# A change to a kernel

A Trainium2 kernel in Tile. Each change is traced through the code before it is run; then its result is given, and at the end why.

## The inputs

From the reference program:

~~~python
kernel_name = 'mk_adaln_d2_jaxref_r8_933be4'
~~~

The reference program's inputs, by name, type and shape:

~~~text
L0_attn_x: float32 [4, 1024, 128]
L0_attn_Wq: float32 [128, 128]
L0_attn_bq: float32 [128]
L0_attn_Wk: float32 [128, 128]
L0_attn_bk: float32 [128]
L0_attn_Wv: float32 [128, 128]
L0_attn_bv: float32 [128]
L0_attn_Wo: float32 [128, 128]
L0_attn_bo: float32 [128]
L0_ffn_gate_w: float32 [16, 128]
L0_ffn_gate_bias: float32 [16]
L0_ffn_w1: float32 [16, 64, 128]
L0_ffn_w2: float32 [16, 128, 64]
L0_ffn_w3: float32 [16, 64, 128]
L0_ffn_ws1: float32 [64, 128]
L0_ffn_ws2: float32 [128, 64]
L0_ffn_ws3: float32 [64, 128]
L0_c: float32 [4, 128]
L0_wmod: float32 [128, 768]
L1_attn_w_qkv: float32 [384, 128]
L1_attn_w_out: float32 [128, 128]
L1_ffn_wqkv: float32 [2, 128, 1536]
L1_ffn_q_scale: float32 [2, 64]
L1_ffn_k_scale: float32 [2, 64]
L1_ffn_wo: float32 [2, 512, 128]
L1_ffn_ln_g: float32 [2, 128]
L1_ffn_ln_b: float32 [2, 128]
L1_ffn_w1: float32 [2, 128, 682]
L1_ffn_b1: float32 [2, 682]
L1_ffn_w2: float32 [2, 341, 128]
L1_ffn_b2: float32 [2, 128]
L1_c: float32 [4, 128]
L1_wmod: float32 [128, 768]
~~~

## The kernel

This version passes the check below. Parts that the changes do not touch are left out, as marked.

~~~python
from contextlib import ExitStack
import numpy as np
import concourse.bass as bass
import concourse.tile as tile
from concourse import mybir
from concourse._compat import with_exitstack
from concourse.masks import make_identity
F32 = mybir.dt.float32
BF16 = mybir.dt.bfloat16
AF = mybir.ActivationFunctionType
ALU = mybir.AluOpType
AX = mybir.AxisListType
PSUM = bass.MemoryType.PSUM
P = 128
B, N, D = 4, 1024, 128
NT = N // P
BLK = 512
NB = N // BLK
NEG = -1.0e30
H0 = 16
E, INTER, TOPK, NG, TOPG = 16, 64, 4, 4, 2
PREFIX = 16
HEADS, DH, DEPTH = 8, 64, 2
HID = 341
CH = (128, 128, 85)
V_BO, V_LG, V_LB, V_B1, V_B2, V_END = 0, 1, 3, 5, 17, 19
C1_END = 1360
R_BQ, R_BV, R_GB, R_QK, R_END = 0, 128, 256, 272, 272 + 2 * 2 * DH
@with_exitstack
def adaln_blocks(ctx: ExitStack, tc: tile.TileContext, a: dict, out: bass.AP):
    nc = tc.nc
    pe, act, dve, pool = nc.tensor, nc.scalar, nc.vector, nc.gpsimd
    cp = ctx.enter_context(tc.tile_pool(name="const", bufs=1))
    res = ctx.enter_context(tc.tile_pool(name="res", bufs=1))
    def const(name, shape, dtype=F32):
        return cp.tile(shape, dtype, tag=name, name=name)
    def const0(name, shape):
        return c0.tile(shape, F32, tag=name, name=name)
    def bc(ap, shape):
        return ap.unsqueeze(len(ap.shape)).to_broadcast(shape)
    hp = ctx.enter_context(tc.tile_pool(name="hT", bufs=1))
    both = ctx.enter_context(ExitStack())
    pre = both.enter_context(tc.tile_pool(name="pre", bufs=1, side="right"))
    ctx0 = ctx.enter_context(ExitStack())
    c0 = ctx0.enter_context(tc.tile_pool(name="const0", bufs=1))
    xp = ctx0.enter_context(tc.tile_pool(name="xin", bufs=4))
    xin = []
    def load_x(b):
        t = xp.tile([P, NT, D], F32, tag="xin", name=f"xin{b}")
        nc.sync.dma_start(out=t, in_=a["x"][b * N : (b + 1) * N, :].rearrange("(t p) d -> p t d", p=P))
        xin.append(t)
# ... lines 52 to 60 left out
    cols = const("cols", [P, V_END])
# ... lines 62 to 69 left out
    ident = const("ident", [P, P])
# ... lines 71 to 73 left out
    nhalf = const("nhalf", [P, 4])
    pool.memset(nhalf, -0.5)
    xT = [res.tile([P, N], F32, tag=f"xT{b}", name=f"xT{b}") for b in range(B)]
    mods = []
    with tc.tile_pool(name="modps", bufs=2, space=PSUM) as mp:
        sc = const("sc", [P, 2, B])
        act.activation(sc, cT, AF.Silu)
        for blk in range(2):
            ps = mp.tile([P, 6, B], F32, tag="mod", name=f"modps{blk}")
# ... lines 83 to 88 left out
            for j in (2, 5):
                sgn = cp.tile([P, B], F32, tag=f"sgn{blk}{j}", name=f"sgn{blk}{j}")
                dve.tensor_scalar(sgn, m[:, j, :], 0.0, 2.0, ALU.is_ge, ALU.mult)
                mag = cp.tile([P, B], F32, tag=f"mag{blk}{j}", name=f"mag{blk}{j}")
                dve.tensor_scalar(mag, m[:, j, :], -1.0, None, ALU.mult)
                dve.tensor_tensor(mag, mag, m[:, j, :], ALU.max)
                dve.tensor_scalar(mag, mag, 0.25, None, ALU.max)
                dve.scalar_tensor_tensor(m[:, j, :], sgn, -1.0, mag, ALU.add, ALU.mult)
            mods.append(m)
    def ln_in(tp, src, wp, name):
        if src is not None:
            for i in range(4):
                pe.transpose(tp[:, i, :], src[:, i * P : (i + 1) * P], ident)
        st = wp.tile([P, 4, 6], F32, tag="st", name=f"st_{name}")
        mv = wp.tile([P, 4, 2], F32, tag="mv", name=f"mv_{name}")
        for i in range(4):
            dve.bn_stats(st[:, i, :], tp[:, i, :])
        for i in range(4):
            dve.bn_aggr(mv[:, i, :], st[:, i, :])
        xh = wp.tile([P, 4, D], F32, tag="xh", name=f"xh_{name}")
        dve.tensor_tensor(xh, tp, mv[:, :, 0:1].to_broadcast([P, 4, D]), ALU.subtract)
        rv = wp.tile([P, 4, 1], F32, tag="rv", name=f"rv_{name}")
        pool.tensor_scalar(rv, mv[:, :, 1:2], 1e-5, None, ALU.add)
        pool.tensor_tensor(rv, rv, nhalf[:, 0:4].unsqueeze(2), ALU.pow)
        pool.tensor_tensor(xh, xh, rv.to_broadcast([P, 4, D]), ALU.mult)
        return xh
    def ln_out(tq, xh, dst, scale, bias):
        for i in range(4):
            pe.transpose(tq[:, i * P : (i + 1) * P], xh[:, i, :], ident)
        act.activation(dst, tq, AF.Identity, bias=bias, scale=scale)
    m = mods[0]
    hT = [hp.tile([P, N], F32, tag=f"hT{b}", name=f"hT{b}") for b in range(B)]
    wgate = const0("wgate", [P, E])
    nc.sync.dma_start(out=wgate, in_=a["wgate"])
    tri = const0("tri", [P, NG * NG])
    nc.sync.dma_start(out=tri, in_=a["tri"].partition_broadcast(P))
    w1 = const0("w1", [P, E * INTER])
    nc.sync.dma_start(out=w1, in_=a["w1"])
    w3 = const0("w3", [P, E * INTER])
    nc.sync.dma_start(out=w3, in_=a["w3"])
# ... lines 129 to 143 left out
    with tc.tile_pool(name="mkp", bufs=1) as wp:
        mk32 = wp.tile([P, 2 * P + 64], F32, tag="mk32", name="mk32")
        nc.sync.dma_start(out=mk32, in_=a["masks"])
        dve.tensor_copy(mk, mk32)
        c32 = wp.tile([P, C1_END], F32, tag="c32", name="c32")
# ... lines 149 to 157 left out
    KB = 32
    W3 = 3 * KB
    NC = N // KB
    NG8 = B * NT
    hm32, hm64 = hx[:, 0:32], hx[:, 32:96]
    ps = both.enter_context(tc.tile_pool(name="ps", bufs=1, space=PSUM))
    kept1 = {}
    odd = []
    def of(b):
        return odd[0] if b % 2 else pre
    def queries(b, k):
        s = slice(k * BLK, (k + 1) * BLK)
        if k == 0:
            kept1[b, "q"] = of(b).tile([P, N], F32, tag="q", name=f"q1_{b}")
        qp = ps.tile([P, BLK], F32, tag="m", name=f"qp_{b}_{k}")
        pe.matmul(qp, lhsT=wqkv1[:, 0, :], rhs=hT[b][:, s], start=True, stop=True)
        act.activation(kept1[b, "q"][:, s], qp, AF.Copy, scale=scale1)
    def keys(b, k):
        s = slice(k * BLK, (k + 1) * BLK)
        if k == 0:
            kept1[b, "kx"] = of(b).tile([P, NC, 4, KB], F32, tag="kx", name=f"kx_{b}")
            kept1[b, "kg"] = of(b).tile([P, H0, PREFIX], F32, tag="kg", name=f"kg_{b}")
            kept1[b, "nmt"] = of(b).tile([P, N + 2 * KB], BF16, tag="nmt", name=f"nmt_{b}")
            pool.memset(kept1[b, "nmt"][:, N:], 0.0)
        kx, kg = kept1[b, "kx"], kept1[b, "kg"]
        kp = ps.tile([P, BLK], F32, tag="m", name=f"kp_{b}_{k}")
        pe.matmul(kp, lhsT=wqkv1[:, 1, :], rhs=hT[b][:, s], start=True, stop=True)
        kt = pre.tile([P, BLK], F32, tag="k", name=f"k1_{b}_{k}", bufs=2)
# ... lines 186 to 196 left out
    def prefix_values(b):
        hr = pre.tile([P, 8, PREFIX], F32, tag="hrg", name=f"hrg_{b}", bufs=2)
        pool.tensor_copy(hr, hT[b][:, 0:PREFIX].unsqueeze(1).to_broadcast([P, 8, PREFIX]))
        vp = ps.tile([P, D], F32, tag="m", name=f"vgp_{b}")
        pe.matmul(vp, lhsT=hr.rearrange("p h k -> p (h k)"), rhs=wqkv1[:, 2, :], start=True, stop=True)
        vg = pre.tile([P, 2, 64], F32, tag="vg", name=f"vg_{b}", bufs=2)
        dve.tensor_tensor(vg, vp.rearrange("p (g c) -> p g c", g=2), hm64.unsqueeze(1).to_broadcast([P, 2, 64]), ALU.mult)
        kept1[b, "vg"] = vg
    def scores(b, t):
        nt = f"{b}_{t}"
        q1, kx, kg = kept1[b, "q"], kept1[b, "kx"], kept1[b, "kg"]
        S = [ps.tile([P, 512], F32, tag="s", name=f"s_{nt}_{j}", bufs=4) for j in range(4)]
# ... lines 209 to 226 left out
        mx = pre.tile([P, H0], F32, tag="mx", name=f"mx_{nt}", bufs=3)
        for j in range(4):
            dve.tensor_reduce(mx[:, 4 * j : 4 * j + 4], sv[j], AX.X, ALU.max, negate=True)
        nm = pre.tile([P, 4, 2, H0], BF16, tag="nm", name=f"nm_{nt}", bufs=3)
# ... lines 231 to 234 left out
    def maxima(b, t):
        nm, S = kept1[b, t, "nm"]
        tp = S[:, 448:512].bitcast(BF16)
        pe.transpose(tp, nm.rearrange("p r l h -> p (r l h)"), identb)
        act.copy(kept1[b, "nmt"][:, t * P : (t + 1) * P], tp)
# ... lines 240 to 242 left out
    with (
        tc.tile_pool(name="b0d", bufs=2, space=bass.MemoryType.DRAM) as dr,
        tc.tile_pool(name="b0c", bufs=1) as wc,
        tc.tile_pool(name="b0r", bufs=1) as wr,
        tc.tile_pool(name="b0b", bufs=2) as wb,
        tc.tile_pool(name="b0", bufs=3) as wp,
        tc.manual_schedule(engines={mybir.EngineType.PE}),
    ):
        kept = {}
        def mid(name, shape=(P, BLK)):
            return ps.tile(list(shape), F32, tag="t", name=name, bufs=2)
        def blk(k):
            return slice(k * BLK, (k + 1) * BLK)
        def norm0(b, k):
            kept[b, k, "xh"] = ln_in(xin[b][:, 4 * k : 4 * k + 4, :], None, wp, f"h0_{b}_{k}")
        def features(b, k):
            tp = mid(f"xtr_{b}_{k}")
            for i in range(4):
                pe.transpose(tp[:, i * P : (i + 1) * P], xin[b][:, 4 * k + i, :], ident)
            act.copy(xT[b][:, blk(k)], tp)
        def norm_in(b, k, nm):
            kept[b, k, "xh"] = ln_in(mid(f"in_{nm}_{b}_{k}", (P, 4, D)), xT[b][:, blk(k)], wp, f"{nm}_{b}_{k}")
        def norm_out(b, k, nm, mm, jscale, jbias):
            ln_out(mid(f"out_{nm}_{b}_{k}"), kept.pop((b, k, "xh")), hT[b][:, blk(k)], mm[:, jscale, b : b + 1], mm[:, jbias, b : b + 1])
        def qv(b, k, half):
            nm = f"{b}_{k}"
            if half == 0:
                q = kept[b, k, "q"] = wp.tile([P, 4, D], F32, tag="q", name=f"q_{nm}")
                v = kept[b, k, "v"] = wp.tile([P, 4, D + 1], F32, tag="v", name=f"v_{nm}")
# ... lines 272 to 283 left out
            red = wp.tile([P, 4 * H0], F32, tag="red", name=f"red_{nm}")
# ... lines 285 to 287 left out
            sm = wp.tile([P, 4 * H0], F32, tag="sm", name=f"sm_{nm}")
# ... lines 289 to 291 left out
            ek = kept[b, k, "ek"] = wp.tile([P, 4, D], F32, tag="ek", bufs=2, name=f"ek_{nm}")
            act.activation(ek, q, AF.Exp)
        def context(b, k):
            if k == 0:
                kept[b, "qT"] = wb.tile([P, N], F32, tag="qT", name=f"qT0_{b}")
                kept[b, "ctx"] = ps.tile([P, D + 1], F32, tag="m", name=f"ctx_{b}")
# ... lines 298 to 306 left out
            rs = wp.tile([P, 1], F32, tag="rs", name=f"rs_{b}")
            dve.reciprocal(rs, cps[:, D : D + 1])
            cx = kept[b, "cx"] = wp.tile([P, H0, 8], F32, tag="cx", name=f"cx_{b}")
            dve.tensor_scalar(cx, cps[:, 0:D].rearrange("p (h e) -> p h e", e=8), rs, s_attn, ALU.mult, ALU.mult)
            dve.tensor_tensor(cx, cx, bc(hm16, [P, H0, 8]), ALU.mult)
        def turn_context(b):
            tp = mid(f"cxtr_{b}")
            pe.transpose(tp[:, 0:P], kept[b, "cx"].rearrange("p h e -> p (h e)"), ident)
            kept[b, "cxT"] = wp.tile([P, D], F32, tag="cxT", name=f"cxT_{b}")
            act.copy(kept[b, "cxT"], tp[:, 0:P])
        def join_context(b):
            mps = mid(f"mps_{b}")
            pe.matmul(mps[:, 0:D], lhsT=kept[b, "cxT"], rhs=wo0, start=True, stop=True)
            kept[b, "mo"] = wp.tile([P, D], F32, tag="mo", name=f"mo_{b}")
            act.copy(kept[b, "mo"], mps[:, 0:D])
        def attended(b, k):
            ops = mid(f"o0_{b}_{k}")
            pe.matmul(ops, lhsT=kept[b, "mo"], rhs=kept[b, "qT"][:, blk(k)], start=True, stop=True)
            og = wp.tile([P, BLK], F32, tag="og", bufs=2, name=f"og_{b}_{k}")
            act.activation(og, ops, AF.Identity, bias=gabo[:, b : b + 1], scale=m[:, 2, b : b + 1])
            pool.tensor_tensor(xT[b][:, blk(k)], xT[b][:, blk(k)], og, ALU.add)
        def group_rank(gm, nm):
            shape = [P, NT, NG, NG]
            own, other = gm.unsqueeze(3).to_broadcast(shape), gm.unsqueeze(2).to_broadcast(shape)
            eq, gt = wr.tile(shape, F32, tag="geq", name=f"geq_{nm}"), wr.tile(shape, F32, tag="ggt", name=f"ggt_{nm}")
# ... lines 332 to 337 left out
            r = wr.tile([P, NT, NG], F32, tag="rank", name=f"rank_{nm}")
            dve.tensor_reduce(r, gt, AX.X, ALU.add)
            return r
        run_ = [wr.tile([P, NT, 8 + E], F32, tag=f"run{i}", name=f"run{i}") for i in range(3)]
        for x in run_:
            pool.memset(x[:, :, 0:8], 0.0)
        def route(b):
# ... lines 345 to 347 left out
            so = wr.tile([P, NT, E], F32, tag="so", name=f"so_{b}")
            act.activation(so, lg, AF.Sigmoid)
            sb = wr.tile([P, NT, E], F32, tag="sb", name=f"sb_{b}")
            dve.tensor_tensor(sb, so, rows[:, R_GB : R_GB + E].unsqueeze(1).to_broadcast([P, NT, E]), ALU.add)
            gm = wr.tile([P, NT, NG], F32, tag="gm", name=f"gm_{b}")
# ... lines 353 to 355 left out
            pen = wr.tile([P, NT, NG], F32, tag="pen", name=f"pen_{b}")
# ... lines 357 to 361 left out
            top = wr.tile([P, NT, 8], F32, tag="top", name=f"top_{b}")
# ... lines 363 to 368 left out
            n = wr.tile([P, NT, 1], F32, tag="above", name=f"above_{b}")
# ... lines 370 to 375 left out
            cb = kept[b, "comb"] = wr.tile([P, NT, E], F32, tag="comb", name=f"comb{b}", bufs=2)
            dve.tensor_tensor(cb, sb, so, ALU.mult)
        def spread(b, k):
            tp = mid(f"combtr_{b}_{k}")
            for i in range(4):
                pe.transpose(tp[0:E, i * P : (i + 1) * P], kept[b, "comb"][:, 4 * k + i, :], ident)
            ct = wb.tile([E, BLK], F32, tag="ct", name=f"ct_{b}_{k}")
            act.copy(ct, tp[0:E, :])
            cd = dr.tile([E, BLK], F32, tag="cd", name=f"cd_{b}_{k}")
            nc.sync.dma_start(out=cd, in_=ct)
            cw = kept[b, k, "cw"] = wc.tile([P, E // 2, BLK], F32, tag="cw", name=f"cw_{b}_{k}", bufs=2)
            for e in range(E):
                j = e % 2 * INTER
                nc.sync.dma_start(out=cw[j : j + INTER, e // 2, :], in_=cd[e : e + 1, :].partition_broadcast(INTER))
        def shared_hidden(b):
            hh = []
            for i in range(2):
                h = ps.tile([P, BLK], F32, tag="s", name=f"hs{i}_{b}", bufs=4)
                for k in range(NB):
                    pe.matmul(h[k * INTER : (k + 1) * INTER, :], lhsT=ws13[:, i, :], rhs=hT[b][:, blk(k)], start=True, stop=True)
                hh.append(h)
            u = wp.tile([P, BLK], F32, tag="u", name=f"us_{b}")
            act.activation(u, hh[0], AF.Silu)
            g = kept[b, "gs"] = wb.tile([P, BLK], F32, tag="gs", name=f"gs_{b}")
            dve.tensor_tensor(g, u, hh[1], ALU.mult)
        def hidden(b, k, c):
            nm = f"{b}_{k}_{c}"
            hh = []
            for w in (w1, w3):
                h = ps.tile([P, BLK], F32, tag="s", name=f"h_{nm}", bufs=4)
                pe.matmul(h, lhsT=w[:, c * P : (c + 1) * P], rhs=hT[b][:, blk(k)], start=True, stop=True)
                hh.append(h)
            u = wp.tile([P, BLK], F32, tag="u", name=f"u_{nm}")
            act.activation(u, hh[0], AF.Silu)
            pool.tensor_tensor(u, u, kept[b, k, "cw"][:, c, :], ALU.mult)
            g = kept[b, k, c, "g"] = wp.tile([P, BLK], F32, tag="g", name=f"g_{nm}")
            dve.tensor_tensor(g, u, hh[1], ALU.mult)
        def mixed(b, k, c):
            if c == 0:
                kept[b, "y"] = ps.tile([P, BLK], F32, tag="o", name=f"y_{b}_{k}")
                at = slice(k * INTER, (k + 1) * INTER)
                pe.matmul(kept[b, "y"], lhsT=ws2[at, :], rhs=kept[b, "gs"][at, :], start=True, stop=False)
            y = kept[b, "y"]
            pe.matmul(y, lhsT=w2[:, c, :], rhs=kept.pop((b, k, c, "g")), start=False, stop=(c == E // 2 - 1))
            if c == E // 2 - 1:
                dve.scalar_tensor_tensor(xT[b][:, blk(k)], y, m[:, 5, b : b + 1], xT[b][:, blk(k)], ALU.mult, ALU.add)
        rest = (lambda: None,)
        def first(b):
            r = [(norm0, b, 0), (features, b, 0), (norm0, b, 1), (norm_out, b, 0, "h0", m, 1, 0), (features, b, 1)]
            r += [(qv, b, 0, 0), (norm_out, b, 1, "h0", m, 1, 0), (qv, b, 0, 1), (qv, b, 1, 0), (qv, b, 1, 1)]
            return r + [rest, rest, (context, b, 0), rest, (context, b, 1)]
        def second(b):
            r = [(turn_context, b), (join_context, b), (attended, b, 0), (attended, b, 1)]
            r += [rest, (norm_in, b, 0, "h1"), (norm_in, b, 1, "h1"), rest, rest]
            r += [(norm_out, b, 0, "h1", m, 4, 3), (norm_out, b, 1, "h1", m, 4, 3)]
            return r + [(route, b)]
        def third(b):
            mm = mods[1]
            r = [(norm_in, b, k, "h2") for k in range(NB)]
            return r + [(norm_out, b, k, "h2", mm, 1, 0) for k in range(NB)]
        def run(steps):
            for f, *args in steps:
                f(*args)
        def braid(*chains):
            out = []
            for i in range(max(lag + len(c) for lag, c in chains)):
                for lag, c in chains:
                    out += c[max(0, i - lag) : max(0, i - lag + 1)]
            return out
        chain = first(0) + second(0)
        more = first(1) + first(2)
        run(braid((0, chain), (12, more[: len(chain) - 12])))
        more = more[len(chain) - 12 :]
# ... lines 449 to 483 left out
    c1 = ctx.enter_context(tc.tile_pool(name="const1", bufs=1))
    def const1(name, shape):
        return c1.tile(shape, F32, tag=name, name=name)
    wl = []
    for l in range(DEPTH):
# ... lines 489 to 492 left out
        for j, r in enumerate(CH):
            nc.sync.dma_start(out=w[3][:r, j, :], in_=a["mw2"][l][j * P : j * P + r, :])
        wl.append(w)
    abs_ = [const1(f"ab_{l}", [P, 2, NT, 2, DH]) for l in range(DEPTH)]
    hsp = ctx.enter_context(tc.tile_pool(name="hs", bufs=2))
    hs = {}
    def shift(key, b, lo, hi):
        h = hs[key] = hsp.tile([P, hi - lo], F32, tag=f"hs{hi - lo}", name="hs_" + "_".join(map(str, key)))
        nc.sync.dma_start(out=h[0:64, :], in_=hT[b][0:64, lo:hi])
        if lo == 0:
            pool.memset(h[64:128, 0:1], 0.0)
            nc.sync.dma_start(out=h[64:128, 1:], in_=hT[b][64:128, 0 : hi - 1])
        else:
            nc.sync.dma_start(out=h[64:128, :], in_=hT[b][64:128, lo - 1 : hi - 1])
    def rotary(tab, ab, l):
        here = tc.keep_in_program_order
        qk0 = R_QK + l * 2 * DH
        for w in range(2):
            for half in range(2):
                to, of = slice(32 * half, 32 * half + 32), qk0 + w * DH + 32 - 32 * half
                here(pool.tensor_tensor(
                    ab[:, 1, :, w, to], tab[:, 1, :, w, to], rows[:, of : of + 32].unsqueeze(1).to_broadcast([P, NT, 32]), ALU.mult
                ))
            of = qk0 + w * DH
            here(pool.tensor_tensor(
                ab[:, 0, :, w, :], tab[:, 0, :, w, :], rows[:, of : of + DH].unsqueeze(1).to_broadcast([P, NT, DH]), ALU.mult
            ))
        for i in range(2):
            here(pool.tensor_scalar(ab[:, i, :, 0, :], ab[:, i, :, 0, :], 8.0, None, ALU.mult))
    m = mods[1]
    with (
        tc.tile_pool(name="w6o", bufs=1) as wo6,
        tc.tile_pool(name="w6b", bufs=2) as wb,
        tc.tile_pool(name="w6", bufs=3) as wp,
        tc.manual_schedule(engines={mybir.EngineType.PE}),
    ):
        odd.append(wo6)
        tab = wb.tile([P, 2, NT, 2, DH], F32, tag="tab", name="tab", bufs=1)
        nc.sync.dma_start(out=tab, in_=a["tab"])
        def values(b, t):
            hr = wp.tile([P, 4, 4, KB], F32, tag="hr", name=f"hr_{b}_{t}")
            pool.tensor_copy(hr, hT[b][:, t * P : (t + 1) * P].rearrange("p (c k) -> p c k", k=KB).unsqueeze(2).to_broadcast([P, 4, 4, KB]))
            vp = ps.tile([P, 4, D], F32, tag="m", name=f"vp_{b}_{t}")
            for c in range(4):
                pe.matmul(vp[:, c, :], lhsT=hr[:, c].rearrange("p h k -> p (h k)"), rhs=wqkv1[:, 2, :], start=True, stop=True)
            v = wp.tile([P, 16, 32], F32, tag="vb", name=f"vb_{b}_{t}", bufs=4)
            dve.tensor_tensor(v, vp.rearrange("p c (j e) -> p (c j) e", e=32), hm32.unsqueeze(1).to_broadcast([P, 16, 32]), ALU.mult)
            kept1[b, t, "v"] = v
        def weights(b, t, js):
            nt = f"{b}_{t}"
            q1, kx, nmt = kept1[b, "q"], kept1[b, "kx"], kept1[b, "nmt"]
            T = {}
            for j in js:
                rw = slice(32 * j, 32 * j + 32)
                T[j] = ps.tile([P, 4, W3], F32, tag="t", name=f"t_{nt}_{j}", bufs=2)
# ... lines 548 to 560 left out
            for j in js:
                pt = wp.tile([P, 4, W3], F32, tag="pt", name=f"pt_{nt}_{j}", bufs=14)
                act.activation(pt, T[j], AF.Exp)
                kept1[b, t, "p", j] = pt
        def prefix(b, t):
            s = slice(t * P, (t + 1) * P)
            q1, kg, nmt = kept1[b, "q"], kept1[b, "kg"], kept1[b, "nmt"]
            G = kept1.pop("go", None)
            if G is None:
                G = ps.tile([P, 4, P], F32, tag="o", name=f"o_{b}_{t}_x")
            G = G[:, 2:4, :]
# ... lines 572 to 576 left out
            pg = wp.tile([P, 2, P], F32, tag="pg", name=f"pg_{b}_{t}")
            act.activation(pg, G, AF.Exp)
            kept1[b, t, "pg"] = pg
        def outputs(b, t):
            O = ps.tile([P, 4, P], F32, tag="o", name=f"o_{b}_{t}")
# ... lines 582 to 599 left out
            if t % 4 == 0:
                kept1[b, t // 4, "os"] = wb.tile([P, BLK], F32, tag="os", name=f"os_{b}_{t}")
            os = kept1[b, t // 4, "os"]
            rs = wp.tile([P, P], F32, tag="rs", name=f"rs_{b}_{t}")
            dve.reciprocal(rs, O[:, 1, :])
            dve.tensor_tensor(os[:, (t % 4) * P : (t % 4 + 1) * P], O[:, 0, :], rs, ALU.mult)
        def project_out(b, k):
            s = slice(k * BLK, (k + 1) * BLK)
            yp = ps.tile([P, BLK], F32, tag="m", name=f"y1_{b}_{k}")
            pe.matmul(yp, lhsT=wout1, rhs=kept1[b, k, "os"], start=True, stop=True)
            dve.scalar_tensor_tensor(xT[b][:, s], yp, mods[1][:, 2, b : b + 1], xT[b][:, s], ALU.mult, ALU.add)
        def tokens(b, k, nm):
            tp = ps.tile([P, BLK], F32, tag="m", name=f"in_{nm}_{b}_{k}")
            for i in range(4):
                pe.transpose(tp[:, i * P : (i + 1) * P], xT[b][:, k * BLK + i * P : k * BLK + (i + 1) * P], ident)
            xt = wb.tile([P, 4, D], F32, tag="xt", name=f"xt_{nm}_{b}_{k}", bufs=1)
            act.copy(xt.rearrange("p i d -> p (i d)"), tp)
            kept1[b, k, "xh"] = ln_in(xt, None, wb, f"{nm}_{b}_{k}")
        def normed(b, k, nm):
            j = 1 if nm == "h2" else 4
            tq = ps.tile([P, BLK], F32, tag="m", name=f"out_{nm}_{b}_{k}")
            ln_out(tq, kept1.pop((b, k, "xh")), hT[b][:, k * BLK : (k + 1) * BLK], m[:, j, b : b + 1], m[:, j - 1, b : b + 1])
            if k == NB - 1 and b < 2 and nm == "h3":
                shift((0, b), b, 0, N)
        def when(g, f, *args):
            if 0 <= g < NG8:
                f(*divmod(g, NT), *args)
# ... lines 627 to 653 left out
    yT = hT
    with (
        tc.tile_pool(name="p8s", bufs=2, space=PSUM) as pS,
        tc.tile_pool(name="p8m", bufs=6, space=PSUM) as pM,
        tc.tile_pool(name="w8b", bufs=2) as wb,
        tc.tile_pool(name="w8", bufs=3) as wp,
        tc.manual_schedule(engines={mybir.EngineType.PE}),
    ):
        kept = {}
        def project(l, b, t, w):
            nt = f"{l}_{b}_{t}_{w}"
            if w == 0:
                kept[l, b, t, "ss"] = wp.tile([P, 2, HEADS], F32, tag="ss", name=f"ss_{nt}", bufs=5)
            ps = pM.tile([P, BLK], F32, tag="mid", name=f"qk_{nt}")
            pe.matmul(ps, lhsT=hs[l, b][:, t * P : (t + 1) * P], rhs=wl[l][0][:, w, :], start=True, stop=True)
            ph = ps.rearrange("p (h e) -> p h e", e=DH)
            sq = wp.tile([P, HEADS, DH], F32, tag="sq", name=f"sq_{nt}", bufs=2)
            act.activation(sq, ph, AF.Square)
            co = wp.tile([P, HEADS, DH], F32, tag=f"co{w}", name=f"co_{nt}")
            dve.tensor_tensor(co, ph, abs_[l][:, 0, t, w, :].unsqueeze(1).to_broadcast([P, HEADS, DH]), ALU.mult)
            si = wp.tile([P, HEADS, DH], F32, tag="si", name=f"si_{nt}", bufs=2)
            ex = bass.AP(tensor=ps.tensor, offset=ps.offset + 32, ap=[ps.ap[0], [DH, HEADS], [-32, 2], [1, 32]])
            sn = abs_[l][:, 1, t, w, :].rearrange("p (i e) -> p i e", i=2).unsqueeze(1).to_broadcast([P, HEADS, 2, 32])
            dve.tensor_tensor(si.rearrange("p h (i e) -> p h i e", i=2), ex, sn, ALU.mult)
            ss = kept[l, b, t, "ss"]
            dve.tensor_reduce(ss[:, w, :], sq, AX.X, ALU.add)
            if w == 1:
                pool.tensor_scalar(ss, ss, 1.0e-24, None, ALU.max)
                pool.tensor_tensor(ss, ss, nhalf[:, 0:2].unsqueeze(2).to_broadcast([P, 2, HEADS]), ALU.pow)
            pool.tensor_tensor(co, co, si, ALU.add)
            if w == 1:
                pool.tensor_tensor(co, co, bc(ss[:, 1, :], [P, HEADS, DH]), ALU.mult)
            kept[l, b, t, "co", w] = co
        def turn(l, b, t, w):
            nt = f"{l}_{b}_{t}_{w}"
            co = kept.pop((l, b, t, "co", w)).rearrange("p h e -> p (h e)")
            tp = pM.tile([P, 4, P], F32, tag="mid", name=f"qktr_{nt}")
            for i in range(4):
                pe.transpose(tp[:, i, :], co[:, i * P : (i + 1) * P], ident)
            if w == 0:
                kept[l, b, t, "q"] = wp.tile([P, 4, P], F32, tag="qT", name=f"qT_{nt}")
                act.copy(kept[l, b, t, "q"], tp)
                return
            if t == 0:
                kept[l, b, "k"] = wb.tile([P, 4, 64 + N], F32, tag="kT", name=f"kT_{nt}", bufs=1)
                pool.memset(kept[l, b, "k"][:, :, 0:64], 0.0)
            dve.tensor_copy(kept[l, b, "k"][:, :, 64 + t * P : 64 + (t + 1) * P], tp)
        def values(l, b, t):
            nt = f"{l}_{b}_{t}"
            ps = pM.tile([P, BLK], F32, tag="mid", name=f"v_{nt}")
            pe.matmul(ps, lhsT=hs[l, b][:, t * P : (t + 1) * P], rhs=wl[l][0][:, 2, :], start=True, stop=True)
            v = wp.tile([P, HEADS, DH + 1], F32, tag="v", name=f"vs_{nt}")
            pool.memset(v[:, :, DH : DH + 1], 1.0)
            act.copy(v[:, :, 0:DH], ps.rearrange("p (h e) -> p h e", e=DH))
            ve = wp.tile([P, HEADS, DH + 1], F32, tag="ve", name=f"ve_{nt}")
# ... lines 709 to 714 left out
        def scores(l, b, t):
            nt = f"{l}_{b}_{t}"
            q, k = kept[l, b, t, "q"], kept[l, b, "k"]
            S = [pS.tile([P, 4, P], F32, tag="s", name=f"s_{nt}_{j}") for j in range(2)]
# ... lines 719 to 731 left out
            mx = wp.tile([P, 2, 4], F32, tag="mx", name=f"mx_{nt}")
# ... lines 733 to 736 left out
            for j in range(2):
                pr = wp.tile([P, 4, P], F32, tag="pr", name=f"pr_{nt}_{j}", bufs=4)
# ... lines 739 to 741 left out
        def flip(l, b, t, j):
            nt = f"{l}_{b}_{t}_{j}"
            pr = kept.pop((l, b, t, "pr", j))
            tp = pM.tile([P, 4, P], F32, tag="mid", name=f"ptr_{nt}")
            for c in range(4):
                pe.transpose(tp[:, c, :], pr[:, c, :], ident)
            pt = wp.tile([P, 4, P], F32, tag="pt", name=f"pt_{nt}", bufs=4)
            act.copy(pt, tp)
            kept[l, b, t, "pt", j] = pt
        def outputs(l, b, t, j):
            nt = f"{l}_{b}_{t}_{j}"
            pt = kept.pop((l, b, t, "pt", j))
            o = pM.tile([P, BLK], F32, tag="mid", name=f"o_{nt}")
# ... lines 755 to 759 left out
            rs = wp.tile([P, 4, 1], F32, tag="rs", name=f"rs_{nt}", bufs=4)
            dve.reciprocal(rs, o[:, :, DH : DH + 1])
            if j == 0:
                kept[l, b, t, "o"] = wp.tile([P, 4, 2, DH], F32, tag="on", name=f"on_{nt}", bufs=2)
            dve.tensor_tensor(kept[l, b, t, "o"][:, :, j, :], o[:, :, 0:DH], rs.to_broadcast([P, 4, DH]), ALU.mult)
        def back(l, b, t):
            nt = f"{l}_{b}_{t}"
            on = kept.pop((l, b, t, "o"))
            tp = pM.tile([P, 4, P], F32, tag="mid", name=f"otr_{nt}")
            for c in range(4):
                pe.transpose(tp[:, c, :], on[:, c, :, :].rearrange("p j e -> p (j e)"), ident)
            i = t % 4
            if i == 0:
                kept[l, b, t // 4, "os"] = wb.tile([P, 4, BLK], F32, tag="os", name=f"os_{nt}")
            act.copy(kept[l, b, t // 4, "os"][:, :, i * P : (i + 1) * P], tp)
        def project_out(l, b, k):
            s = slice(k * BLK, (k + 1) * BLK)
            os = kept[l, b, k, "os"]
            yp = pM.tile([P, BLK], F32, tag="mid", name=f"yp_{l}_{b}_{k}")
            for c in range(4):
                pe.matmul(yp, lhsT=wl[l][1][:, c, :], rhs=os[:, c, :], start=(c == 0), stop=(c == 3))
            dve.tensor_tensor(yT[b][:, s], yT[b][:, s], yp, ALU.add)
        def norm_in(b, k, src, key):
            tp = pM.tile([P, 4, D], F32, tag="mid", name=f"in_{key}_{b}_{k}")
            kept[key, b, k] = ln_in(tp, src, wp, f"{key}_{b}_{k}")
        def norm_out(b, k, dst, key, scale, bias):
            tq = pM.tile([P, BLK], F32, tag="mid", name=f"out_{key}_{b}_{k}")
            ln_out(tq, kept.pop((key, b, k)), dst, scale, bias)
        def after3(b, k, step):
            s = slice(k * BLK, (k + 1) * BLK)
            if step == 0:
                norm_in(b, k, xT[b][:, s], "h3")
            else:
                norm_out(b, k, yT[b][:, s], "h3", m[:, 4, b : b + 1], m[:, 3, b : b + 1])
        def mlp_shift(l, b, k):
            shift(("m", l, b, k), b, k * BLK, (k + 1) * BLK)
        def mlp_in(l, b, k):
            norm_in(b, k, hs["m", l, b, k], f"m{l}")
        def mlp_out(l, b, k):
            hn = kept["hn", b, k] = wp.tile([P, BLK], F32, tag="hn", name=f"hn{l}_{b}_{k}", bufs=2)
            norm_out(b, k, hn, f"m{l}", cols[:, V_LG + l : V_LG + l + 1], cols[:, V_LB + l : V_LB + l + 1])
        def mlp_gate(l, b, k):
            for j, r in enumerate(CH):
                nm = f"{l}_{b}_{k}_{j}"
                gp = pM.tile([P, BLK], F32, tag="mid", name=f"gm_{nm}")
                pe.matmul(gp[:r], lhsT=wl[l][2][:, HID + j * P : HID + j * P + r], rhs=kept["hn", b, k], start=True, stop=True)
                g = kept["ge", b, k, j] = wp.tile([P, BLK], F32, tag="ge", name=f"ge_{nm}")
                bg = V_B1 + 6 * l + 3 + j
                act.activation(g[:r], gp[:r], AF.Gelu, bias=cols[:r, bg : bg + 1])
        def mlp_up(l, b, k):
            for j, r in enumerate(CH):
                nm = f"{l}_{b}_{k}_{j}"
                ap = pM.tile([P, BLK], F32, tag="mid", name=f"a_{nm}")
                pe.matmul(ap[:r], lhsT=wl[l][2][:, j * P : j * P + r], rhs=kept["hn", b, k], start=True, stop=True)
                g, ba = kept["ge", b, k, j], V_B1 + 6 * l + j
                dve.scalar_tensor_tensor(g[:r], ap[:r], cols[:r, ba : ba + 1], g[:r], ALU.add, ALU.mult)
        def mlp_down(l, b, k):
            s = slice(k * BLK, (k + 1) * BLK)
            y = pM.tile([P, BLK], F32, tag="mid", name=f"ym{l}_{b}_{k}")
            for j, r in enumerate(CH):
                pe.matmul(y, lhsT=wl[l][3][:r, j, :], rhs=kept["ge", b, k, j][:r], start=(j == 0), stop=(j == 2))
            dve.scalar_tensor_tensor(yT[b][:, s], y, cols[:, V_B2 + l : V_B2 + l + 1], yT[b][:, s], ALU.add, ALU.add)
            if l == DEPTH - 1:
                dve.scalar_tensor_tensor(xT[b][:, s], yT[b][:, s], m[:, 5, b : b + 1], xT[b][:, s], ALU.mult, ALU.add)
        def write(b, k):
            tp = pM.tile([P, BLK], F32, tag="mid", name=f"otr_{b}_{k}")
            for i in range(4):
                pe.transpose(tp[:, i * P : (i + 1) * P], xT[b][:, k * BLK + i * P : k * BLK + (i + 1) * P], ident)
            o = wp.tile([P, 4, D], F32, tag="out", name=f"out_{b}_{k}", bufs=2)
            act.copy(o.rearrange("p t d -> p (t d)"), tp)
            r0 = b * N + k * BLK
            nc.sync.dma_start(out=out[r0 : r0 + BLK, :].rearrange("(t p) d -> p t d", p=P), in_=o)
        steps = {}
        def at(g, f, *args):
            steps.setdefault(g, []).append((f, args))
        last = B - 1
        for k in range(NB):
            at(k, after3, last, k, 0)
            at(2 + k, after3, last, k, 1)
        for l in range(DEPTH):
            for b in range(B):
                g = (l * B + b) * NT
                if (l, b) not in hs:
                    at(g - 4, shift, (l, b), b, 0, N)
                fast = l == DEPTH - 1 and b == last
                for k, f, later, sooner in (
                    (0, mlp_shift, 8, 7), (0, mlp_in, 9, 8), (0, mlp_out, 11, 9), (0, mlp_gate, 12, 9), (0, mlp_up, 13, 10),
                    (1, mlp_shift, 12, 11), (1, mlp_in, 13, 12), (0, mlp_down, 14, 12), (1, mlp_out, 15, 13),
                    (1, mlp_gate, 16, 13), (1, mlp_up, 17, 14), (1, mlp_down, 18, 15),
                ):
                    at(g + (sooner if fast else later), f, l, b, k)
                if l == DEPTH - 1:
                    at(g + (13 if fast else 16), write, b, 0)
                    at(g + (16 if fast else 20), write, b, 1)
        tiles = DEPTH * B * NT
        def when(g, f, *args):
            if 0 <= g < tiles:
                f(g // (B * NT), g // NT % B, g % NT, *args)
        for g in range(-2, tiles + 12):
# ... lines 859 to 872 left out
            f0 = g - 7 if g < tiles - 2 else g - 6
            if f0 % 4 == 0 and 0 <= f0 < tiles and g != tiles - 1:
                project_out(f0 // (B * NT), f0 // NT % B, f0 % NT // 4)
            for f, args in side[1:]:
                f(*args)
def _masks():
    p = np.arange(P)[:, None] % 64
    c = np.arange(P)[None, :]
    d = p - (c - 64)
    out = [p == c % 64, np.where((d >= 0) & (d <= 64), 0.0, NEG), np.full((P, 64), NEG)]
    return np.concatenate([x.astype(np.float32) for x in out], 1)
# ... lines 884 to 909 left out
def _own_head():
    p = np.arange(P)[:, None]
    return np.concatenate([p // n == np.arange(w)[None, :] // 8 for n, w in ((32, 32), (16, 64))], 1).astype(np.float32)
def _head_masks():
    p = np.arange(P)[:, None]
    parts = [p // 8 == np.arange(H0)[None, :], (p // 8) % 4 == np.arange(4)[None, :]]
    return np.concatenate(parts, 1).astype(np.float32)
def _tri():
    return (np.arange(NG)[None, :] < np.arange(NG)[:, None]).reshape(1, -1).astype(np.float32)
# ... lines 919 to 927 left out
    scale = base[None, :] ** power[:, None]
    scale = np.concatenate([scale, scale], -1)
# ... lines 930 to 938 left out
    cols = np.concatenate(
        [
            i["L0_attn_bo"].reshape(1, D),
            i["L1_ffn_ln_g"],
            i["L1_ffn_ln_b"],
            b1.reshape(DEPTH * 6, P),
# ... lines 945 to 982 left out
def kernel(**inputs):
# ... lines 984 to 987 left out
    aps = {
        k: nc.dram_tensor(f"in_{k}", list(v.shape), mybir.dt.from_np(v.dtype), kind="ExternalInput").ap() for k, v in arrays.items()
    }
    out = nc.dram_tensor("out_0", [B * N, D], F32, kind="ExternalOutput").ap()
# ... lines 992 to 996 left out
~~~

## The check

Each version is built for the chip and then run in the instruction-level simulator with its race detector on. The run must end, and the outputs must be finite and agree with the reference within bounds. A version can fail by a data race, a semaphore race, a deadlock, NaN or inf, wrong values, a read of memory that it has not written, or a refusal by the build. The simulator fills memory that was never written with NaN and refuses most reads of bytes that still belong to an earlier tile. Tile gives a tile its slot at its first write; tiles of one tag take their slots in the order in which the code first writes them, while other ready work may be reordered; a deadlock over slots is found when the kernel is built.

## Change 1, to the kernel above

~~~diff
--- before.py
+++ after.py
@@ -95,29 +95,32 @@
                 dve.tensor_scalar(mag, mag, 0.25, None, ALU.max)
                 dve.scalar_tensor_tensor(m[:, j, :], sgn, -1.0, mag, ALU.add, ALU.mult)
             mods.append(m)
-    def ln_in(tp, src, wp, name):
+    def ln_in(tp, src, wp, name, n=4):
         if src is not None:
             for i in range(4):
                 pe.transpose(tp[:, i, :], src[:, i * P : (i + 1) * P], ident)
         st = wp.tile([P, 4, 6], F32, tag="st", name=f"st_{name}")
         mv = wp.tile([P, 4, 2], F32, tag="mv", name=f"mv_{name}")
-        for i in range(4):
+        for i in range(n):
             dve.bn_stats(st[:, i, :], tp[:, i, :])
-        for i in range(4):
+        for i in range(n):
             dve.bn_aggr(mv[:, i, :], st[:, i, :])
         xh = wp.tile([P, 4, D], F32, tag="xh", name=f"xh_{name}")
-        dve.tensor_tensor(xh, tp, mv[:, :, 0:1].to_broadcast([P, 4, D]), ALU.subtract)
+        dve.tensor_tensor(xh[:, 0:n], tp[:, 0:n], mv[:, 0:n, 0:1].to_broadcast([P, n, D]), ALU.subtract)
         rv = wp.tile([P, 4, 1], F32, tag="rv", name=f"rv_{name}")
-        pool.tensor_scalar(rv, mv[:, :, 1:2], 1e-5, None, ALU.add)
-        pool.tensor_tensor(rv, rv, nhalf[:, 0:4].unsqueeze(2), ALU.pow)
-        pool.tensor_tensor(xh, xh, rv.to_broadcast([P, 4, D]), ALU.mult)
+        pool.tensor_scalar(rv[:, 0:n], mv[:, 0:n, 1:2], 1e-5, None, ALU.add)
+        pool.tensor_tensor(rv[:, 0:n], rv[:, 0:n], nhalf[:, 0:n].unsqueeze(2), ALU.pow)
+        pool.tensor_tensor(xh[:, 0:n], xh[:, 0:n], rv[:, 0:n].to_broadcast([P, n, D]), ALU.mult)
         return xh
-    def ln_out(tq, xh, dst, scale, bias):
-        for i in range(4):
+    def ln_out(tq, xh, dst, scale, bias, n=4):
+        for i in range(n):
             pe.transpose(tq[:, i * P : (i + 1) * P], xh[:, i, :], ident)
-        act.activation(dst, tq, AF.Identity, bias=bias, scale=scale)
+        act.activation(dst, tq[:, 0 : n * P], AF.Identity, bias=bias, scale=scale)
     m = mods[0]
-    hT = [hp.tile([P, N], F32, tag=f"hT{b}", name=f"hT{b}") for b in range(B)]
+    hT0 = [hp.tile([P, 4 + N], F32, tag=f"hT{b}", name=f"hT{b}") for b in range(B)]
+    for x in hT0:
+        pool.memset(x[:, 0:4], 0.0)
+    hT = [x[:, 4:] for x in hT0]
     wgate = const0("wgate", [P, E])
     nc.sync.dma_start(out=wgate, in_=a["wgate"])
     tri = const0("tri", [P, NG * NG])
@@ -496,14 +499,10 @@
     abs_ = [const1(f"ab_{l}", [P, 2, NT, 2, DH]) for l in range(DEPTH)]
     hsp = ctx.enter_context(tc.tile_pool(name="hs", bufs=2))
     hs = {}
-    def shift(key, b, lo, hi):
-        h = hs[key] = hsp.tile([P, hi - lo], F32, tag=f"hs{hi - lo}", name="hs_" + "_".join(map(str, key)))
-        nc.sync.dma_start(out=h[0:64, :], in_=hT[b][0:64, lo:hi])
-        if lo == 0:
-            pool.memset(h[64:128, 0:1], 0.0)
-            nc.sync.dma_start(out=h[64:128, 1:], in_=hT[b][64:128, 0 : hi - 1])
-        else:
-            nc.sync.dma_start(out=h[64:128, :], in_=hT[b][64:128, lo - 1 : hi - 1])
+    def shift(l, b):
+        h = hs[l, b] = hsp.tile([P, N], F32, tag="hs", name=f"hs_{l}_{b}")
+        nc.sync.dma_start(out=h[0:64, :], in_=hT[b][0:64, :])
+        nc.sync.dma_start(out=h[64:128, :], in_=hT0[b][64:128, 3 : 3 + N])
     def rotary(tab, ab, l):
         here = tc.keep_in_program_order
         qk0 = R_QK + l * 2 * DH
@@ -620,7 +619,7 @@
             tq = ps.tile([P, BLK], F32, tag="m", name=f"out_{nm}_{b}_{k}")
             ln_out(tq, kept1.pop((b, k, "xh")), hT[b][:, k * BLK : (k + 1) * BLK], m[:, j, b : b + 1], m[:, j - 1, b : b + 1])
             if k == NB - 1 and b < 2 and nm == "h3":
-                shift((0, b), b, 0, N)
+                shift(0, b)
         def when(g, f, *args):
             if 0 <= g < NG8:
                 f(*divmod(g, NT), *args)
@@ -663,7 +662,7 @@
         def project(l, b, t, w):
             nt = f"{l}_{b}_{t}_{w}"
             if w == 0:
-                kept[l, b, t, "ss"] = wp.tile([P, 2, HEADS], F32, tag="ss", name=f"ss_{nt}", bufs=5)
+                kept[l, b, t, "ss"] = wp.tile([P, 2, HEADS], F32, tag="ss", name=f"ss_{nt}", bufs=4)
             ps = pM.tile([P, BLK], F32, tag="mid", name=f"qk_{nt}")
             pe.matmul(ps, lhsT=hs[l, b][:, t * P : (t + 1) * P], rhs=wl[l][0][:, w, :], start=True, stop=True)
             ph = ps.rearrange("p (h e) -> p h e", e=DH)
@@ -772,63 +771,67 @@
             if i == 0:
                 kept[l, b, t // 4, "os"] = wb.tile([P, 4, BLK], F32, tag="os", name=f"os_{nt}")
             act.copy(kept[l, b, t // 4, "os"][:, :, i * P : (i + 1) * P], tp)
-        def project_out(l, b, k):
-            s = slice(k * BLK, (k + 1) * BLK)
-            os = kept[l, b, k, "os"]
-            yp = pM.tile([P, BLK], F32, tag="mid", name=f"yp_{l}_{b}_{k}")
+        def project_out(l, b, lo, hi):
+            w, i = hi - lo, lo % BLK
+            os = kept[l, b, lo // BLK, "os"]
+            yp = pM.tile([P, BLK], F32, tag="mid", name=f"yp_{l}_{b}_{lo}")[:, 0:w]
             for c in range(4):
-                pe.matmul(yp, lhsT=wl[l][1][:, c, :], rhs=os[:, c, :], start=(c == 0), stop=(c == 3))
-            dve.tensor_tensor(yT[b][:, s], yT[b][:, s], yp, ALU.add)
-        def norm_in(b, k, src, key):
-            tp = pM.tile([P, 4, D], F32, tag="mid", name=f"in_{key}_{b}_{k}")
-            kept[key, b, k] = ln_in(tp, src, wp, f"{key}_{b}_{k}")
-        def norm_out(b, k, dst, key, scale, bias):
-            tq = pM.tile([P, BLK], F32, tag="mid", name=f"out_{key}_{b}_{k}")
-            ln_out(tq, kept.pop((key, b, k)), dst, scale, bias)
+                pe.matmul(yp, lhsT=wl[l][1][:, c, :], rhs=os[:, c, i : i + w], start=(c == 0), stop=(c == 3))
+            dve.tensor_tensor(yT[b][:, lo:hi], yT[b][:, lo:hi], yp, ALU.add)
         def after3(b, k, step):
             s = slice(k * BLK, (k + 1) * BLK)
             if step == 0:
-                norm_in(b, k, xT[b][:, s], "h3")
+                tp = pM.tile([P, 4, D], F32, tag="mid", name=f"in_h3_{b}_{k}")
+                kept["h3", b, k] = ln_in(tp, xT[b][:, s], wp, f"h3_{b}_{k}")
             else:
-                norm_out(b, k, yT[b][:, s], "h3", m[:, 4, b : b + 1], m[:, 3, b : b + 1])
-        def mlp_shift(l, b, k):
-            shift(("m", l, b, k), b, k * BLK, (k + 1) * BLK)
-        def mlp_in(l, b, k):
-            norm_in(b, k, hs["m", l, b, k], f"m{l}")
-        def mlp_out(l, b, k):
-            hn = kept["hn", b, k] = wp.tile([P, BLK], F32, tag="hn", name=f"hn{l}_{b}_{k}", bufs=2)
-            norm_out(b, k, hn, f"m{l}", cols[:, V_LG + l : V_LG + l + 1], cols[:, V_LB + l : V_LB + l + 1])
-        def mlp_gate(l, b, k):
+                tq = pM.tile([P, BLK], F32, tag="mid", name=f"out_h3_{b}_{k}")
+                ln_out(tq, kept.pop(("h3", b, k)), yT[b][:, s], m[:, 4, b : b + 1], m[:, 3, b : b + 1])
+        def mlp_in(l, b, lo, hi):
+            n = (hi - lo) // P
+            tp = pM.tile([P, 4, D], F32, tag="mid", name=f"in_m{l}_{b}_{lo}")
+            for i in range(n):
+                for e in range(2):
+                    rw, c = slice(64 * e, 64 * e + 64), 4 + lo + i * P - e
+                    pe.transpose(tp[:, i, rw], hT0[b][rw, c : c + P], ident[rw, rw])
+            kept["m", b, lo] = ln_in(tp, None, wp, f"m{l}_{b}_{lo}", n=n)
+        def mlp_out(l, b, lo, hi):
+            hn = wp.tile([P, BLK], F32, tag="hn", name=f"hn{l}_{b}_{lo}", bufs=2)
+            kept["hn", b, lo] = hn[:, 0 : hi - lo]
+            tq = pM.tile([P, BLK], F32, tag="mid", name=f"out_m{l}_{b}_{lo}")
+            ln_out(tq, kept.pop(("m", b, lo)), kept["hn", b, lo], cols[:, V_LG + l : V_LG + l + 1], cols[:, V_LB + l : V_LB + l + 1], (hi - lo) // P)
+        def mlp_gate(l, b, lo, hi):
+            w = hi - lo
             for j, r in enumerate(CH):
-                nm = f"{l}_{b}_{k}_{j}"
-                gp = pM.tile([P, BLK], F32, tag="mid", name=f"gm_{nm}")
-                pe.matmul(gp[:r], lhsT=wl[l][2][:, HID + j * P : HID + j * P + r], rhs=kept["hn", b, k], start=True, stop=True)
-                g = kept["ge", b, k, j] = wp.tile([P, BLK], F32, tag="ge", name=f"ge_{nm}")
+                nm = f"{l}_{b}_{lo}_{j}"
+                gp = pM.tile([P, BLK], F32, tag="mid", name=f"gm_{nm}")[:r, 0:w]
+                pe.matmul(gp, lhsT=wl[l][2][:, HID + j * P : HID + j * P + r], rhs=kept["hn", b, lo], start=True, stop=True)
+                g = wp.tile([P, w], F32, tag=f"ge{w}", name=f"ge_{nm}", bufs=3 if w == BLK else 6)
+                g = kept["ge", b, lo, j] = g[:r]
                 bg = V_B1 + 6 * l + 3 + j
-                act.activation(g[:r], gp[:r], AF.Gelu, bias=cols[:r, bg : bg + 1])
-        def mlp_up(l, b, k):
+                act.activation(g, gp, AF.Gelu, bias=cols[:r, bg : bg + 1])
+        def mlp_up(l, b, lo, hi):
             for j, r in enumerate(CH):
-                nm = f"{l}_{b}_{k}_{j}"
-                ap = pM.tile([P, BLK], F32, tag="mid", name=f"a_{nm}")
-                pe.matmul(ap[:r], lhsT=wl[l][2][:, j * P : j * P + r], rhs=kept["hn", b, k], start=True, stop=True)
-                g, ba = kept["ge", b, k, j], V_B1 + 6 * l + j
-                dve.scalar_tensor_tensor(g[:r], ap[:r], cols[:r, ba : ba + 1], g[:r], ALU.add, ALU.mult)
-        def mlp_down(l, b, k):
-            s = slice(k * BLK, (k + 1) * BLK)
-            y = pM.tile([P, BLK], F32, tag="mid", name=f"ym{l}_{b}_{k}")
+                ap = pM.tile([P, BLK], F32, tag="mid", name=f"a_{l}_{b}_{lo}_{j}")[:r, 0 : hi - lo]
+                pe.matmul(ap, lhsT=wl[l][2][:, j * P : j * P + r], rhs=kept["hn", b, lo], start=True, stop=True)
+                g, ba = kept["ge", b, lo, j], V_B1 + 6 * l + j
+                dve.scalar_tensor_tensor(g, ap, cols[:r, ba : ba + 1], g, ALU.add, ALU.mult)
+        def mlp_down(l, b, lo, hi):
+            s = slice(lo, hi)
+            y = pM.tile([P, BLK], F32, tag="mid", name=f"ym{l}_{b}_{lo}")[:, 0 : hi - lo]
             for j, r in enumerate(CH):
-                pe.matmul(y, lhsT=wl[l][3][:r, j, :], rhs=kept["ge", b, k, j][:r], start=(j == 0), stop=(j == 2))
+                pe.matmul(y, lhsT=wl[l][3][:r, j, :], rhs=kept["ge", b, lo, j], start=(j == 0), stop=(j == 2))
             dve.scalar_tensor_tensor(yT[b][:, s], y, cols[:, V_B2 + l : V_B2 + l + 1], yT[b][:, s], ALU.add, ALU.add)
             if l == DEPTH - 1:
                 dve.scalar_tensor_tensor(xT[b][:, s], yT[b][:, s], m[:, 5, b : b + 1], xT[b][:, s], ALU.mult, ALU.add)
-        def write(b, k):
-            tp = pM.tile([P, BLK], F32, tag="mid", name=f"otr_{b}_{k}")
-            for i in range(4):
-                pe.transpose(tp[:, i * P : (i + 1) * P], xT[b][:, k * BLK + i * P : k * BLK + (i + 1) * P], ident)
-            o = wp.tile([P, 4, D], F32, tag="out", name=f"out_{b}_{k}", bufs=2)
-            act.copy(o.rearrange("p t d -> p (t d)"), tp)
-            r0 = b * N + k * BLK
-            nc.sync.dma_start(out=out[r0 : r0 + BLK, :].rearrange("(t p) d -> p t d", p=P), in_=o)
+        def write(l, b, lo, hi):
+            n = (hi - lo) // P
+            tp = pM.tile([P, BLK], F32, tag="mid", name=f"otr_{b}_{lo}")
+            for i in range(n):
+                pe.transpose(tp[:, i * P : (i + 1) * P], xT[b][:, lo + i * P : lo + (i + 1) * P], ident)
+            o = wp.tile([P, 4, D], F32, tag="out", name=f"out_{b}_{lo}", bufs=2)
+            act.copy(o[:, 0:n].rearrange("p t d -> p (t d)"), tp[:, 0 : n * P])
+            r0 = b * N
+            nc.sync.dma_start(out=out[r0 + lo : r0 + hi, :].rearrange("(t p) d -> p t d", p=P), in_=o[:, 0:n])
         steps = {}
         def at(g, f, *args):
             steps.setdefault(g, []).append((f, args))
@@ -840,22 +843,32 @@
             for b in range(B):
                 g = (l * B + b) * NT
                 if (l, b) not in hs:
-                    at(g - 4, shift, (l, b), b, 0, N)
-                fast = l == DEPTH - 1 and b == last
-                for k, f, later, sooner in (
-                    (0, mlp_shift, 8, 7), (0, mlp_in, 9, 8), (0, mlp_out, 11, 9), (0, mlp_gate, 12, 9), (0, mlp_up, 13, 10),
-                    (1, mlp_shift, 12, 11), (1, mlp_in, 13, 12), (0, mlp_down, 14, 12), (1, mlp_out, 15, 13),
-                    (1, mlp_gate, 16, 13), (1, mlp_up, 17, 14), (1, mlp_down, 18, 15),
+                    at(g - 4, shift, l, b)
+                if l == DEPTH - 1 and b == last:
+                    continue
+                for k, f, after in (
+                    (0, mlp_in, 9), (0, mlp_out, 11), (0, mlp_gate, 12), (0, mlp_up, 13), (1, mlp_in, 13), (0, mlp_down, 14),
+                    (1, mlp_out, 15), (1, mlp_gate, 16), (1, mlp_up, 17), (1, mlp_down, 18),
                 ):
-                    at(g + (sooner if fast else later), f, l, b, k)
+                    at(g + after, f, l, b, k * BLK, (k + 1) * BLK)
                 if l == DEPTH - 1:
-                    at(g + (13 if fast else 16), write, b, 0)
-                    at(g + (16 if fast else 20), write, b, 1)
+                    at(g + 16, write, l, b, 0, BLK)
+                    at(g + 20, write, l, b, BLK, N)
         tiles = DEPTH * B * NT
+        parts = ((0, BLK), (BLK, BLK + 2 * P), (BLK + 2 * P, N))
+        for g, fs in (
+            (-1, ((project_out, 0),)),
+            (0, ((mlp_in, 0), (project_out, 1))),
+            (1, ((mlp_out, 0), (mlp_in, 1), (mlp_gate, 0))),
+            (2, ((mlp_out, 1), (mlp_gate, 1), (project_out, 2), (mlp_up, 0), (mlp_in, 2), (mlp_down, 0), (mlp_up, 1), (mlp_out, 2))),
+            (3, ((mlp_gate, 2), (mlp_down, 1), (mlp_up, 2), (write, 0), (mlp_down, 2), (write, 1), (write, 2))),
+        ):
+            for f, i in fs:
+                at(tiles + g, f, DEPTH - 1, last, *parts[i])
         def when(g, f, *args):
             if 0 <= g < tiles:
                 f(g // (B * NT), g // NT % B, g % NT, *args)
-        for g in range(-2, tiles + 12):
+        for g in range(-2, tiles + 4):
             side = steps.get(g, [])
             when(g, scores)
             when(g + 2, project, 0)
@@ -870,9 +883,10 @@
             when(g - 2, outputs, 1)
             when(g, values)
             when(g - 3, back)
-            f0 = g - 7 if g < tiles - 2 else g - 6
-            if f0 % 4 == 0 and 0 <= f0 < tiles and g != tiles - 1:
-                project_out(f0 // (B * NT), f0 // NT % B, f0 % NT // 4)
+            f0 = g - 7
+            if f0 % 4 == 0 and 0 <= f0 < tiles - NT:
+                lo = f0 % NT * P
+                project_out(f0 // (B * NT), f0 // NT % B, lo, lo + BLK)
             for f, args in side[1:]:
                 f(*args)
 def _masks():
~~~

### Trace

1. Hunks in order.
   - `ln_in`, `ln_out`: gain `n`; tags `st`, `mv`, `xh`, `rv` keep their shapes, accesses narrow to `0:n`.
   - `hT0`: [P, 4+N], columns 0:4 zeroed by `pool.memset`; `hT` becomes the view `x[:, 4:]`.
   - `shift(l, b)`: whole batch only, tag `hs`; the memset and the `hs512` tag go.
   - `shift` call in `normed`: new arguments.
   - `ss`: bufs 5 to 4.
   - `project_out` and the MLP functions: take `lo, hi`. `mlp_in` transposes two 64-row halves straight from `hT0`. New tags `ge512`, `ge256`.
   - Step table: the last batch gets three parts; the main loop ends at `tiles + 4`; `project_out` in the loop stops at `tiles - NT`.

2. Narrowed `ln_in`. With n=2, `bn_stats` fills `st[:, 0:2]`, `bn_aggr` fills `mv[:, 0:2]`, and every later access is cut to `0:n`. `ln_out` transposes n blocks and its activation reads `tq[:, 0 : n * P]`. No unwritten column is read.

3. Padded `hT`. `hT0[b][64:128, 3 : 3 + N]` reads columns 3 to 1026 of 1028. Column 3 is zeroed by `pool.memset(x[:, 0:4], 0.0)`, and the rest are token columns 0 to 1022. In `mlp_in` with lo=0, e=1, c = 3 and the read is 3:131, the same shift. For lo=768, i=1, e=0, c = 900 and the read ends at 1028, in bounds.

4. Does the shifted read see a column already updated by the MLP? For lo=512, e=1 the first column is token 511, which `mlp_down` of part 0 overwrites. Middle batches put `(1, mlp_in, 13)` before `(0, mlp_down, 14)`. In the last batch, part 1 reads at tiles+1 and part 0 goes down at tiles+2; part 2 reads token 767 at tiles+2 ahead of `(mlp_down, 0)`, with `(mlp_down, 1)` at tiles+3. Program order gives the pre-MLP value, and Tile's tracked accesses order the engines.

5. `project_out` against `back`. Tiles = 2*4*8 = 64, last batch base 56. `back` handles t = g-3-56: t=3 at g=62, t=5 at 64, t=7 at 66. Part 0 projects at 63, part 1 at 64, part 2 at 66. At 64 the list starts with batch 2's `mlp_gate` and `write`, so part 1 is in `side[1:]`, after `back`; at 66 batch 2's `mlp_down` is first, so part 2 also follows `back`. For lo=768 the key is 1 and the slice is 256:512. For other batches f0 = base gives g = base+7, before `mlp_in` at base+9; the second half gives base+11, before base+13.

6. Slots of `ge512` (3). Batch 2's second gate is at 48+16 = 64, its down at 66, and the last batch's part 0 gate at 65. The three Gelu writes wait for the down at 66 and hold three of the six `mid` banks. PE does not wait on `ge` in the gate, and at 66 the printed steps near the down need few further `mid` tiles (`back` needs one), whose ACT copies may be taken ahead of the blocked Gelus. Three banks remain. The old table also placed that gate at 56+9 = 65, with the same down at 66. `ge256` has six slots for exactly six tiles. `hn` has two: the third follows both `mlp_up` 0 and 1.

7. `ss` with four slots: project runs two tiles ahead of scores, so about three are live; the exact readers are in left-out lines of `scores`. Space: `hs512` frees 4096 bytes and `ge256` adds 6144; `ss` loses 64 and `hT` gains 128. The total cannot be formed from the printed lines.

8. Transposes in `mlp_in`: input rows 64:128 and `ident[rw, rw]` both start at 64, a legal row position; the output is [128, 64] inside one bank. Can the two halves collide? They are different row tiles, issued back to back, writing one bank on all four quadrants. The Trainium skill, on PSUM, says different row tiles may not access one bank at the same time and that such writes were measured to raise a collision. Tile gives the two PE instructions queue order only. On the chip this is a real hazard. Whether the race detector treats two writes of one in-order engine as a conflict is not settled by the printed lines. It stays open as a possible failure.

9. Does every step in `steps` get run? The loop is now `for g in range(-2, tiles + 4)`, so the last g is 67. Last part: `tiles + 3` = 67, run. Batch 2, layer 1: base (4+2)*8 = 48. Its entries are `mlp_in` at 57 and 61, the down steps at 62 and 66, `write` of 0:BLK at 64, and `at(g + 20, write, l, b, BLK, N)` at 68. Key 68 is outside the range. Batch 1 has base 40 and writes at 60, run. Only batch 2's second half misses its write. The old loop ended at tiles+12 and reached 75.

10. Is key 68 picked up elsewhere? `steps` is read by `steps.get(g, [])` inside the loop, and after the loop the function ends at `def _masks()`. The left-out lines lie within the loop body, which never sees g=68. The other writers of `out` cover only their own rows: `out[r0 + lo : r0 + hi, :]`. So rows 2*1024+512 to 2*1024+1023 of `out` receive no DMA. `xT[2][:, 512:]` is computed at 66 and never leaves SBUF.

11. Consequence. `out` is an `ExternalOutput` tensor; memory never written holds NaN in the simulator, so 512 output rows stay NaN. No kernel instruction reads them; the output check meets them.

12. Weighing. The missing write is certain on every schedule. The row-tile sharing in step 8 would show earlier, during the run, but only if the detector counts it. The remaining places closed, apart from `ss` readers and the space total, which rest on left-out lines. The forecast is that the build and run end and the unwritten half of batch 2 appears as NaN in the output, with a bank conflict as the main alternative.

Verdict before the run: it produces NaN or inf (chance of passing: 3 in 100).

### Result

The version failed with a data race.

~~~text
PsumBankConflict: PSUM bank conflict (core 0): PE WRITE(in_m0_0_0_8653) and the earlier PE WRITE(in_m0_0_0_8653) both use PSUM bank 3, partitions 0-31, and nothing orders them: the earlier instruction is PE instruction #5154 and engine PE is only synchronized with PE instructions through #5136. PSUM collision: two Tensor Engine matmuls from different row tiles (stationary operands at SBUF partitions 0 and 64, tiling mode 64x128) write the same PSUM bank quadrant (partitions 0-127 and 0-127) without ordering. The PE array runs different row tiles of one tiling mode concurrently; on trn2 this is NRT error 1004 (PSUM_COLLISION) at 4 or more fp32 columns per matmul and silently wrong sums at 1-2 columns.
Prior Instruction I-8654 :  PE Matmult wait:S[Activation_49]>=506 out=[dt.float32@in_m0_0_0_8653_set:[[512, 128], [1, 64]]] in=[dt.float32@ident_95_set:[[128, 64], [1, 64]], dt.float32@hT0_164_set+4:[[1028, 64], [1, 128]]] start_tensor_calc=True stop_tensor_calc=True is_transpose=True tile_size=(64, 128) tile_position=(0, 0) 
Current Instruction I-8655 :  PE Matmult out=[dt.float32@in_m0_0_0_8653_set+64:[[512, 128], [1, 64]]] in=[dt.float32@ident_95_set+8256:[[128, 64], [1, 64]], dt.float32@hT0_164_set+65795:[[1028, 64], [1, 128]]] start_tensor_calc=True stop_tensor_calc=True is_transpose=True tile_size=(64, 128) tile_position=(64, 0) 
~~~

## Trying a fix

Step 8 found this: in `in_m0_0_0`, the transposes at partitions 0 and 64 (mode 64x128) share bank 3 unordered. One row tile must produce both halves; full-height matmuls keep the layout. Step 9's missing write, key 68, also needs mending: the loop must reach it.

~~~diff
--- before.py
+++ after.py
@@ -793,5 +793,5 @@
                 for e in range(2):
                     rw, c = slice(64 * e, 64 * e + 64), 4 + lo + i * P - e
-                    pe.transpose(tp[:, i, rw], hT0[b][rw, c : c + P], ident[rw, rw])
+                    pe.matmul(tp[:, i, rw], lhsT=hT0[b][:, c : c + P], rhs=ident[:, rw], start=True, stop=True)
             kept["m", b, lo] = ln_in(tp, None, wp, f"m{l}_{b}_{lo}", n=n)
         def mlp_out(l, b, lo, hi):
@@ -869,5 +869,5 @@
             if 0 <= g < tiles:
                 f(g // (B * NT), g // NT % B, g % NT, *args)
-        for g in range(-2, tiles + 4):
+        for g in range(-2, tiles + 5):
             side = steps.get(g, [])
             when(g, scores)
~~~

Each matmul contracts all 128 rows with 64 identity columns, so it picks the wanted features and occupies one full-height row tile; queue order then suffices. Columns of the two outputs are disjoint, so the second `start=True` loses no data. Key 68 now runs its write. No slot or space is added. A zero times a non-finite value would spread NaN, but every column read is written and finite. Later faults hidden by the early stop remain the main risk. Chance of passing: 88 in 100.

The patched version passed the check.

The pass confirms that full-height matmuls end the bank conflict; the patch cures it. No run tested the `tiles + 5` hunk alone, and the patched version was not run on a chip. Given up are the two half-height transposes. "One row tile must produce both halves" is too strong: by the rule, a PSUM tile for each half, joined in `ln_in`, would also end the conflict.

## Why change 1 failed

The Trainium skill on PSUM decides it: different row tiles may not access one bank at the same time, and software must keep them apart; disjoint columns do not help. Before the change, `ln_in` transposed all 128 rows of the shifted copy at once, so one row tile wrote the bank. A chip would be harmed: that page measured error 1004 at four or more fp32 columns, and 64 are written here.

The trace in hindsight. Step 8 found the exact pair and cited the rule, then left it open: "Whether the race detector treats two writes of one in-order engine as a conflict is not settled". The step itself noted that Tile gives only queue order, and the rule says row tiles need more. The start partitions in `rw` and the shared `tp` sufficed to decide.

Step 12 then ranked the missing write first. The conflict is met in the first `mlp_in`, at g=9, before anything at the end of the loop could matter, and it arises in every such call.

Steps 9 and 10 recount correctly, so batch 2's `at(g + 20, write, l, b, BLK, N)` never runs in the failing version. That second fault, and the NaN of step 11, were not shown by a run. The patched version lacks it, since its loop ends at g=68, after the down step at 66.

Step 6's slot argument is borne out, and the `ss` slots and the space total that step 7 left open are closed as to deadlock and space, by the fact that the version was built and reached the simulator. The pass of the patched version, which keeps four `ss` slots, agrees.

To carry over. When transposes or matmuls sit on different row tiles, as when a full 128-row one is split into pieces whose operands start at different partitions, check that no two row tiles can write one PSUM bank in the same quadrant at the same time. A bank for each row tile, or a wait between the two writes, keeps them apart; for row tiles of one tiling mode, disjoint columns and PE issue order do not.
